# A change to a kernel

A Trainium2 kernel in raw Bass. Each change is traced through the code before it is run; then its result is given, and at the end why.

## The inputs

From the reference program:

~~~python
kernel_name = 'mk_pixart_resid_d1_seqx_r4_12a65c'
~~~

The reference program's inputs, by name, type and shape:

~~~text
x: float32 [16, 256, 512]
ctx_2048: float32 [16, 256, 512]
itok_B_779_1933: int32 [16]
L0_ffn_Wg: float32 [512, 8]
L0_ffn_w1: float32 [8, 512, 2048]
L0_ffn_w2: float32 [8, 2048, 512]
~~~

## The kernel

This version passes the check below. Parts that the changes do not touch are left out, as marked.

~~~python
from contextlib import ExitStack
import concourse.bass as bass
import numpy as np
from concourse import mybir
F32 = mybir.dt.float32
F32R = mybir.dt.float32r
I32 = mybir.dt.int32
U32 = mybir.dt.uint32
ALU = mybir.AluOpType
ACT = mybir.ActivationFunctionType
AX = mybir.AxisListType.X
P = 128
B, CH, D = 16, 256, 512
HEADS = 8
HD = CH // HEADS
HPG = P // HD
G = B * CH // P
S = B * CH
NC4 = D // P
E, TOPK, FF = 8, 2, 2048
# ... lines 21 to 23 left out
NF = FF // P
ROW = 528
# ... lines 26 to 28 left out
STACK = 3 * HD
COPIES = 6
MROWS = 2 * HPG
# ... lines 32 to 37 left out
HP = P // 2
# ... lines 39 to 41 left out
RING = 6
FILLS = CAP // P
LW = 16
KR = 5
def live(g):
    return 0 <= g < G
def pair_in(s):
    return s % 2 == 1 and 0 <= (s - 7) // 2 < B
def late(s):
    return s >= G
def disp_tile(disp, n):
    return disp.rearrange("(e n p) w -> e n p w", e=E, p=P)[n // 2, TB * (n % 2):TB * (n % 2) + TB].rearrange(
        "n p w -> p n w")
def bank_turns():
    s_turn, t_turn = {}, {}
    for s in range(SLOTS):
        for c in range(NC4):
            for i in range(HPG):
                if live(s):
# ... lines 61 to 68 stand in the diff
                    t_turn["vt", s - 1] = len(t_turn) + 1
                if i == 1 and c == 3 and (live(s - 5) or pair_in(s)):
                    s_turn["lp", s] = len(s_turn) + 1
                if i == 1 and c == 1 and live(s - 4):
                    s_turn["r", s - 4] = len(s_turn) + 1
    s_turn["total"] = len(s_turn) + 1
    return s_turn, t_turn
def attention_and_dispatch(nc, x_rows, ctx_rows, klen, wg, out_rows, disp, totals, fill, spare,
                           w1, w2, raw, raw_ld, xin, xin_ld):
    s_turn, t_turn = bank_turns()
    with ExitStack() as stack:
        def sb(name, shape, dt=F32):
            return stack.enter_context(nc.sbuf_tensor(name, shape, dt))
        def sem(name):
            return stack.enter_context(nc.semaphore(name))
        def sems(name, n):
            return [sem(f"{name}{i}") for i in range(n)]
        ident = sb("ident", [P, P])
        ones = sb("ones", [P, P])
        earlier = sb("earlier", [P, P])
        wg_sb = sb("wg_sb", [P, NC4, E])
        klen_i = sb("klen_i", [P, B], I32)
        klen_f = sb("klen_f", [P, B])
        sharp = sb("sharp", [P, B])
        nhalf = sb("nhalf", [P, 1])
        tok_i = sb("tok_i", [P, G], I32)
        tok = sb("tok", [P, G])
        e_i = sb("e_i", [P, E], I32)
        e_f = sb("e_f", [P, E])
        e_row0 = sb("e_row0", [P, E])
        e_cap = sb("e_cap", [P, E])
        spare_i = sb("spare_i", [P, E, FILLS], I32)
        spare_0 = sb("spare_0", [P, E, FILLS])
        spare_f = sb("spare_f", [P, E, FILLS])
        spare_over = sb("spare_over", [P, E, FILLS])
        totals_f = sb("totals_f", [P, E])
        xt = [sb(f"xt{i}", [P, D]) for i in range(4)]
        xres = [sb(f"xres{i}", [P, D]) for i in range(4)]
        ct = [sb(f"ct{i}", [P, D]) for i in range(4)]
# ... lines 108 to 114 stand in the diff
        qlo = [sb(f"qlo{i}", [P, D], F32R) for i in range(2)]
        khi = [sb(f"khi{i}", [P, D], F32R) for i in range(2)]
        klo = [sb(f"klo{i}", [P, D], F32R) for i in range(2)]
# ... lines 118 to 124 stand in the diff
        r_wide = sb("r_wide", [HPG * LW, D // LW])
        r_hl = [sb(f"r_hl{i}", [HPG * LW, 2, D // LW], F32R) for i in range(2)]
        r_rows = [sb(f"r_rows{i}", [MROWS, D], F32R) for i in range(2)]
        to_dims = sb("to_dims", [MROWS, P], F32R)
        dims = sb("dims", [HPG, P])
        x1 = [sb(f"x1_{i}", [P, D]) for i in range(2)]
        st2 = [sb(f"st2_{i}", [P, 12]) for i in range(2)]
        xrow = sb("xrow", [P, RING, ROW])
        x2t = sb("x2t", [P, D])
        lg = [sb(f"lg{i}", [P, 2, E]) for i in range(2)]
        lmax = sb("lmax", [P, 2])
        lexp = sb("lexp", [P, 2, E])
        zsum = sb("zsum", [P, 2])
        zinv = sb("zinv", [P, 2])
        pr = sb("pr", [P, 2, E])
        top = sb("top", [P, 2, 8])
        topi = sb("topi", [P, 2, 8], U32)
        hot = sb("hot", [P, 2, TOPK, E])
        picked = sb("picked", [P, 2, E])
        before = [sb(f"before{i}", [P, 2, E]) for i in range(2)]
        over = sb("over", [P, 2, E])
        place = sb("place", [P, 2, E])
        chosen = sb("chosen", [P, 2, TOPK, E])
        rowf = sb("rowf", [P, 2, TOPK])
        rowd = [sb(f"rowd{i}", [P, 2 * TOPK], I32) for i in range(2)]
        zeros = sb("zeros", [P, 2 * TOPK], I32)
        rowi = [sb(f"rowi{i}", [P, 2 * TOPK], I32) for i in range(2)]
        ps_s = [stack.enter_context(nc.psum_tensor(f"ps_s{i}", [P, D], F32)) for i in range(3)]
        ps_t = [stack.enter_context(nc.psum_tensor(f"ps_t{i}", [P, D], F32)) for i in range(3)]
        ps_o = stack.enter_context(nc.psum_tensor("ps_o", [P, D], F32))
        ps_l = stack.enter_context(nc.psum_tensor("ps_l", [P, D], F32))
        klen_ld = sem("klen_ld"); wg_ld = sem("wg_ld")
        zeroed = sem("zeroed")
# ... lines 158 to 165 stand in the diff
        c_ld = sems("c_ld", 4)
        stack_ld = sems("stack_ld", KR)
        mrow_ld = sems("mrow_ld", KR)
        x1_st = sems("x1_st", 2)
        row_st = sems("row_st", RING)
        stat1 = sem("stat1"); var1 = sem("var1"); veps1 = sem("veps1"); rstd1 = sem("rstd1")
        rs1 = sem("rs1"); q_ready = sem("q_ready")
        qhi_ready = sem("qhi_ready"); khi_ready = sem("khi_ready")
# ... lines 174 to 180 stand in the diff
        dims_made = sem("dims_made"); dims_st = sem("dims_st"); x1_ready = sem("x1_ready")
        stat2 = sem("stat2"); var2 = sem("var2"); veps2 = sem("veps2"); rstd2 = sem("rstd2")
        x2_ready = sem("x2_ready"); zeros_ready = sem("zeros_ready")
        lg_saved = sem("lg_saved")
        total_ready = sem("total_ready"); spare_ready = sem("spare_ready")
        rt = {n: sem("rt_" + n) for n in (
            "lmax", "lexp", "zsum", "zinv", "pr", "top", "topi", "hot", "picked", "start", "before", "counted",
            "over", "place", "chosen", "rowf", "rowd", "rowi", "gate")}
        def by_dim(rows, g):
            return rows[g * P:g * P + P, :].rearrange("(h d) l -> d h l", h=HPG)
        def turns(g, ring):
            return g // ring + 1
        block = stack.enter_context(nc.Block())
        @block.sync
        def _(sp):
# ... lines 196 to 205 stand in the diff
                        sp.wait_ge(q_ready, g - 3)
                    sp.dma_start(xt[g % 4][:], by_dim(x_rows, g)).then_inc(x_ld[g % 4], 16)
                    if g >= 4:
                        sp.wait_ge(t_done, t_turn["vt", g - 4])
                        sp.wait_ge(klo_ready, g - 3)
                    sp.dma_start(ct[g % 4][:], by_dim(ctx_rows, g)).then_inc(c_ld[g % 4], 16)
                if s == -3:
                    sp.dma_start(klen_i[:], klen.rearrange("(a b) -> a b", a=1).to_broadcast([P, B])
                                 ).then_inc(klen_ld, 16)
                    sp.dma_start(wg_sb[:], wg.rearrange("(c p) e -> p c e", p=P)).then_inc(wg_ld, 16)
                if live(s - 3):
                    g = s - 3
                    if g >= 4:
                        sp.wait_ge(x1_ready, g - 3)
                    sp.dma_start(xres[g % 4][:], x_rows[g * P:g * P + P, :]).then_inc(res_ld[g % 4], 16)
                if late(s) and live(s - 3):
                    g = s - 3
                    sp.wait_ge(l_saved, g + 1)
                    if g >= 2:
                        sp.wait_ge(r_whole, g - 1)
                    sp.dma_start(l_wide[g % 2][:], l_sb[g % 2][0:P:HD, :].rearrange("h (c q) -> h c q", c=LW)
# ... lines 227 to 230 left out
                    for part in range(2):
                        sp.dma_start(r_rows[g % 2][HPG * part:HPG * part + HPG, :].bitcast(F32
                                     ).rearrange("h (c q) -> h c q", c=LW),
                                     r_hl[g % 2][:, part, :].bitcast(F32)).then_inc(r_ld[g % 2], 16)
# ... lines 235 to 241 left out
                if live(s + 2):
                    g = s + 2
                    if g >= KR:
                        sp.wait_ge(t_done, t_turn["t", g - KR, NC4 - 1, HPG - 1])
                    sp.wait_ge(khi_ready, g + 1)
                    sp.wait_ge(klo_ready, g + 1)
                    for to, k in ((0, khi), (1, klo), (2, khi)):
                        sp.dma_start(kst[g % KR][HD * to:HD * to + HD].bitcast(F32), k[g % 2][:].bitcast(F32)
                                     ).then_inc(stack_ld[g % KR], 16)
                    sp.wait_ge(qhi_ready, g + 1)
                    sp.wait_ge(qlo_ready, g + 1)
                    for to, q in ((0, qhi), (1, qhi), (2, qlo)):
                        sp.dma_start(qst[g % KR][HD * to:HD * to + HD].bitcast(F32), q[g % 2][:].bitcast(F32)
                                     ).then_inc(stack_ld[g % KR], 16)
            for n in range(2):
                sp.wait_ge(x1_st[n], 16 * (G // 2))
            for r in range(RING):
                sp.wait_ge(row_st[r], turns(G - 1 - (G - 1 - r) % RING, RING) * (16 * TOPK))
            sp.dma_start(xin[:].bitcast(F32), disp_tile(disp, 0)).then_inc(xin_ld, 16)
        @block.gpsimd
        def _(pool):
            nc.gpsimd.memset(nhalf[:], -0.5).then_inc(pool_const, 1)
            nc.gpsimd.memset(zeros[:], 0).then_inc(zeros_ready, 1)
            nc.gpsimd.memset(ident[:], 0.0).then_inc(zeroed, 1)
            nc.gpsimd.memset(ones[:], 1.0).then_inc(zeroed, 1)
            nc.gpsimd.iota(tok_i[:], [[P, G]], base=0, channel_multiplier=1).then_inc(pool_const, 1)
            nc.gpsimd.iota(e_i[:], [[1, E]], base=0, channel_multiplier=0).then_inc(pool_const, 1)
            nc.gpsimd.iota(spare_i[:], [[CAP, E], [P, FILLS]], base=0, channel_multiplier=1).then_inc(pool_const, 1)
            pool.wait_ge(zeroed, 2)
            nc.gpsimd.affine_select(out=ident[:], in_=ident[:], compare_op=ALU.not_equal, fill=1.0, base=0,
                                    pattern=[[-1, P]], channel_multiplier=1).then_inc(pool_const, 1)
            nc.gpsimd.affine_select(out=earlier[:], in_=ones[:], compare_op=ALU.is_gt, fill=0.0, base=0,
                                    pattern=[[1, P]], channel_multiplier=-1).then_inc(pool_const, 1)
            pool.wait_ge(pool_const, 6)
            pool.wait_ge(zeros_ready, 1)
            def residual(g):
                pool.wait_ge(s_free, s_turn["r", g])
                pool.wait_ge(res_ld[g % 4], 16 * turns(g, 4))
                if g >= 2:
                    pool.wait_ge(x1_st[g % 2], 16 * turns(g - 2, 2))
# ... lines 282 to 284 left out
            def dispatch(i):
                pool.wait_ge(rt["rowd"], i + 1)
                pool.wait_ge(rt["gate"], i + 1)
                if i >= 2:
                    for g in (2 * i - 4, 2 * i - 3):
                        pool.wait_ge(row_st[g % RING], turns(g, RING) * (16 * TOPK))
# ... lines 291 to 295 left out
                    for k in range(TOPK):
                        r = (2 * i + half) % RING
                        nc.gpsimd.indirect_dma_start(
                            out=disp[:, :], in_=xrow[:, r, :], in_offset=None,
                            out_offset=bass.IndirectOffsetOnAxis(
                                ap=rowi[i % 2][:, TOPK * half + k:TOPK * half + k + 1].bitcast(U32), axis=0),
                            bounds_check=E * CAP - 1, oob_is_err=False).then_inc(row_st[r], 16)
            def root2(g):
                pool.wait_ge(var2, g + 1)
                nc.gpsimd.tensor_scalar(st2[g % 2][:, 8:9], st2[g % 2][:, 7:8], EPS, None, ALU.add
                                        ).then_inc(veps2, 1)
                pool.wait_ge(veps2, g + 1)
                nc.gpsimd.tensor_tensor(st2[g % 2][:, 9:10], st2[g % 2][:, 8:9], nhalf[:], ALU.pow
                                        ).then_inc(rstd2, 1)
            for s in range(-2, SLOTS):
                if s == 0:
                    nc.gpsimd.memset(dims[:], 0.0).then_inc(dims_made, 1)
                    pool.wait_ge(dims_made, 1)
# ... lines 314 to 327 stand in the diff
                    nc.gpsimd.tensor_scalar(st1[g % 2][:, 8:9], st1[g % 2][:, 7:8], EPS, None, ALU.add
                                            ).then_inc(veps1, 1)
                    pool.wait_ge(veps1, g + 1)
                    nc.gpsimd.tensor_tensor(st1[g % 2][:, 9:10], st1[g % 2][:, 8:9], nhalf[:], ALU.pow
# ... lines 332 to 338 stand in the diff
                    g = s + 2
                    if g >= 2:
                        pool.wait_ge(stack_ld[(g - 2) % KR], turns(g - 2, KR) * (16 * COPIES))
                    pool.wait_ge(khi_ready, g + 1)
                    nc.gpsimd.tensor_tensor(klo[g % 2][:], ct[g % 4][:], khi[g % 2][:].bitcast(F32), ALU.subtract
                                            ).then_inc(klo_ready, 1)
                if live(s - 4) and not late(s):
                    residual(s - 4)
                if pair_in(s - 1):
                    dispatch((s - 8) // 2)
                if live(s - 4) and late(s):
                    residual(s - 4)
                    root2(s - 4)
                if live(s + 2):
                    g = s + 2
                    pool.wait_ge(qhi_ready, g + 1)
                    nc.gpsimd.tensor_tensor(qlo[g % 2][:], qf[:], qhi[g % 2][:].bitcast(F32), ALU.subtract
                                            ).then_inc(qlo_ready, 1)
                if live(s - 4) and not late(s):
                    root2(s - 4)
# ... lines 359 to 370 stand in the diff
        def _(act):
            disp_rows = disp.rearrange("(n p) w -> n p w", p=P)
            def keys_high(g):
                if g >= 2:
                    act.wait_ge(stack_ld[(g - 2) % KR], turns(g - 2, KR) * (16 * COPIES))
                act.wait_ge(c_ld[g % 4], 16 * turns(g, 4))
                nc.scalar.activation(khi[g % 2][:], ct[g % 4][:], ACT.Copy).then_inc(khi_ready, 1)
            for s in range(-2, SLOTS):
                for c in range(NC4):
# ... lines 380 to 386 stand in the diff
                            n = 4 * (s - 2) + c
                            act.wait_ge(t_done, t_turn["t", s - 2, c, i])
                            if i == 0 and n >= 3:
# ... lines 390 to 402 stand in the diff
                            act.wait_ge(t_done, k)
                            if g >= 1:
                                act.wait_ge(s_done, s_turn["lp", s - 1])
                            nc.scalar.activation(x2t[:], ps_t[(k - 1) % 3][:], ACT.Copy).then_inc(t_free, 1)
                        if i == 1 and c == 2 and live(s - 1):
                            g = s - 1
                            k = t_turn["vt", g]
                            act.wait_ge(t_done, k)
                            if g >= 4:
                                act.wait_ge(pv_done, 4 * (g - 3))
                            nc.scalar.activation(vt[g % 4][:].rearrange("p c (h d) -> p c d h", h=HPG),
                                                 ps_t[(k - 1) % 3][:].rearrange("p (c d h) -> p c d h", c=NC4, h=HPG),
                                                 ACT.Copy).then_inc(t_free, 1)
                        if (c, i) == (3, 0) and live(s - 3) and not late(s):
                            g = s - 3
                            act.wait_ge(r_ready, g + 1)
                            if g >= 2:
                                act.wait_ge(s_done, s_turn["r", g - 2])
                            for part in range(2):
                                act.dma_start(r_rows[g % 2][HPG * part:HPG * part + HPG, :].bitcast(F32
                                              ).rearrange("h (c q) -> h c q", c=LW),
                                              r_hl[g % 2][:, part, :].bitcast(F32)).then_inc(r_ld[g % 2], 16)
# ... lines 425 to 432 left out
                    if c == 0 and live(s - 3) and not late(s):
                        g = s - 3
                        act.wait_ge(pv_done, 4 * (g + 1))
                        if g >= 2:
                            act.wait_ge(x1_ready, g - 1)
                        nc.scalar.activation(o_sb[g % 2][:], ps_o[:], ACT.Copy).then_inc(o_saved, 1)
                        if g >= 2:
                            act.wait_ge(l_ld[g % 2], 16 * turns(g - 2, 2))
                        nc.scalar.activation(l_sb[g % 2][:], ps_l[:], ACT.Copy).then_inc(l_saved, 1)
                        act.wait_ge(l_saved, g + 1)
                        if g >= 2:
                            act.wait_ge(r_whole, g - 1)
                        act.dma_start(l_wide[g % 2][:], l_sb[g % 2][0:P:HD, :].rearrange("h (c q) -> h c q", c=LW)
                                      ).then_inc(l_ld[g % 2], 16)
                    if c == 1 and s >= 0 and live(s + 2):
                        keys_high(s + 2)
                    if live(s + 2) and c == (1 if s < 0 else 3):
                        g = s + 2
# ... lines 451 to 466 stand in the diff
        def _(dve):
            def bcast(ap, shape):
                return ap.unsqueeze(len(shape) - 1).to_broadcast(shape)
            def q_stats(g):
                dve.wait_ge(x_ld[g % 4], 16 * turns(g, 4))
                if g >= 2:
                    dve.wait_ge(rs1, g - 1)
                nc.vector.bn_stats(st1[g % 2][:, 0:6], xt[g % 4][:]).then_inc(stat1, 1)
            def q_var(g):
                dve.wait_ge(stat1, g + 1)
                nc.vector.bn_aggr(st1[g % 2][:, 6:8], st1[g % 2][:, 0:6]).then_inc(var1, 1)
            def q_scaled(g):
                dve.wait_ge(rs1, g + 1)
                if g >= 1:
                    dve.wait_ge(qlo_ready, g)
                nc.vector.tensor_scalar(qf[:], xt[g % 4][:], st1[g % 2][:, 6:7], st1[g % 2][:, 10:11],
                                        ALU.subtract, ALU.mult).then_inc(q_ready, 1)
            def x_scaled(g):
                dve.wait_ge(rstd2, g + 1)
                if g >= RING:
                    dve.wait_ge(row_st[g % RING], turns(g - RING, RING) * (16 * TOPK))
# ... lines 488 to 494 stand in the diff
                    for i in range(2):
# ... lines 496 to 512 stand in the diff
                    q_var(s + 2)
# ... lines 514 to 520 stand in the diff
                    for i in range(HPG):
                        if live(s):
                            k = s_turn["s", s, c, i]
                            dve.wait_ge(s_done, k)
                            if c == 0 and i == 0 and s >= 2:
                                dve.wait_ge(nmax_ready, s - 1)
                            nc.vector.tensor_reduce(nmax[s % 2][:, i, c:c + 1], ps_s[(k - 1) % 3][:], AX, ALU.max,
                                                    negate=True).then_inc(s_free, 1)
                        if (c, i) == (0, 0) and pair_in(s):
                            n = (s - 7) // 2 + 1
                            dve.wait_ge(lg_saved, s - 5)
                            if n >= 2:
                                dve.wait_ge(rt["lexp"], 2 * n - 2)
                            nc.vector.tensor_reduce(lmax[:], lg[(n - 1) % 2][:], AX, ALU.max, negate=True
                                                    ).then_inc(rt["lmax"], 1)
                        if (c, i) == (0, 1) and live(s - 5) and late(s):
                            x_scaled(s - 5)
                        if (c, i) == (0, 1) and pair_in(s - 1):
                            n = (s - 8) // 2 + 1
                            dve.wait_ge(rt["place"], n)
                            nc.vector.tensor_tensor(chosen[:], hot[:],
                                                    place[:].unsqueeze(2).to_broadcast([P, 2, TOPK, E]), ALU.mult
# ... lines 543 to 550 left out
                                dve.wait_ge(rt["rowi"], n - 2)
                            nc.vector.tensor_copy(rowd[(n - 1) % 2][:], rowf[:].rearrange("p h k -> p (h k)")
                                                  ).then_inc(rt["rowd"], 1)
                        if (c, i) == (3, 0) and live(s - 4):
                            g = s - 4
                            dve.wait_ge(x1_ready, g + 1)
                            nc.vector.bn_stats(st2[g % 2][:, 0:6], x1[g % 2][:]).then_inc(stat2, 1)
                        if (c, i) == (3, 1) and live(s - 4):
                            g = s - 4
                            dve.wait_ge(stat2, g + 1)
                            nc.vector.bn_aggr(st2[g % 2][:, 6:8], st2[g % 2][:, 0:6]).then_inc(var2, 1)
                        if (c, i) == (0, 3) and live(s - 5) and not late(s):
                            x_scaled(s - 5)
                        if (c, i) == (0, 3) and live(s - 3) and late(s):
                            g = s - 3
                            dve.wait_ge(pv_done, 4 * (g + 1))
                            dve.wait_ge(x1_ready, g - 1)
                            dve.wait_ge(o_saved, g)
                            dve.wait_ge(l_saved, g)
# ... lines 570 to 575 stand in the diff
                            n = (s - 7) // 2 + 1
                            dve.wait_ge(rt["lexp"], 2 * n)
                            nc.vector.reduce_sum(zsum[:], lexp[:], AX).then_inc(rt["zsum"], 1)
                            dve.wait_ge(rt["zsum"], n)
                            nc.vector.reciprocal(zinv[:], zsum[:]).then_inc(rt["zinv"], 1)
                        if (c, i) == (1, 1) and pair_in(s):
                            n = (s - 7) // 2 + 1
                            dve.wait_ge(rt["zinv"], n)
                            nc.vector.tensor_tensor(pr[:], lexp[:], bcast(zinv[:], [P, 2, E]), ALU.mult
                                                    ).then_inc(rt["pr"], 1)
                            dve.wait_ge(rt["pr"], n)
                            for h in range(2):
                                nc.vector.max(top[:, h, :], pr[:, h, :]).then_inc(rt["top"], 1)
                            g = s - 7
                            nc.vector.tensor_scalar(xrow[:, g % RING:g % RING + 2, IDCOL].bitcast(I32),
                                                    tok[:, g:g + 2], 1.0, None, ALU.mult)
                        if (c, i) == (1, 0) and live(s + 2):
                            q_var(s + 2)
                        if (c, i) == (2, 2) and live(s - 3):
                            g = s - 3
                            dve.wait_ge(l_ld[g % 2], 16 * turns(g, 2))
# ... lines 597 to 600 left out
                            if g >= 2:
                                dve.wait_ge(r_ld[g % 2], 32 * turns(g - 2, 2))
# ... lines 603 to 611 left out
                        if (c, i) == (1, 3) and pair_in(s):
                            n = (s - 7) // 2 + 1
                            dve.wait_ge(rt["topi"], n * 2)
                            nc.vector.tensor_tensor(hot[:],
                                                    e_f[:].unsqueeze(1).unsqueeze(1).to_broadcast([P, 2, TOPK, E]),
                                                    topi[:, :, 0:TOPK].unsqueeze(3).to_broadcast([P, 2, TOPK, E]),
# ... lines 618 to 636 left out
                        if (c, i) == (3, 1) and live(s - 5):
# ... lines 638 to 640 left out
                            done = nc.vector.tensor_copy(lg[g // 2 % 2][:, g % 2, :], ps_s[(k - 1) % 3][:, 0:E])
                            done.then_inc(lg_saved, 1)
                        if (c, i) == (3, 1) and pair_in(s):
# ... lines 644 to 647 left out
                            nc.vector.tensor_tensor(over[:], pos, e_cap[:].unsqueeze(1).to_broadcast([P, 2, E]), ALU.is_ge
# ... lines 649 to 665 left out
                        if (c, i) == (3, 3) and live(s):
                            dve.wait_ge(s_free, s_turn["s", s, 3, 3])
                            dve.sem_inc(nmax_done, 1)
# ... lines 669 to 686 left out
        def _(pe):
# ... lines 688 to 691 left out
            def t_bank(k):
                if k > 3:
                    pe.wait_ge(t_free, k - 3)
                return ps_t[(k - 1) % 3]
            def weighted(g, c):
                n = 4 * g + c
                pe.wait_ge(t_free, t_turn["t", g, c, HPG - 1])
                if c == 0:
                    pe.wait_ge(t_free, t_turn["vt", g])
# ... lines 701 to 703 left out
                for h in range(HPG):
                    hd = slice(HD * h, HD * h + HD)
                    nc.tensor.matmul(ps_o[hd, :], vt[g % 4][:, c, hd], probs[n % 3][:, h, :],
                                     start=(c == 0), stop=(c == NC4 - 1))
                for h in range(HPG):
                    hd = slice(HD * h, HD * h + HD)
                    done = nc.tensor.matmul(ps_l[hd, :], ones[:, 0:HD], probs[n % 3][:, h, :],
                                            start=(c == 0), stop=(c == NC4 - 1))
                done.then_inc(pv_done, 1)
            pe.wait_ge(pool_const, 6)
            for s in range(SLOTS):
                for c in range(NC4):
                    for i in range(HPG):
                        cols = slice(P * i, P * i + P)
                        if live(s):
                            if c == 0 and i == 0:
                                pe.wait_ge(stack_ld[s % KR], turns(s, KR) * (16 * COPIES))
                            bank = s_bank(s_turn["s", s, c, i])
                            nc.tensor.matmul(bank[:], qst[s % KR][0:STACK, c, cols], kst[s % KR][0:STACK, c, :],
                                             start=True, stop=True).then_inc(s_done, 1)
                        if live(s - 2):
# ... lines 725 to 743 stand in the diff
                            bank = t_bank(t_turn["x2t", g])
                            for q in range(NC4):
                                done = nc.tensor.transpose(bank[:, P * q:P * q + P], xrow[:, g % RING, P * q:P * q + P],
                                                           ident[:])
                            done.then_inc(t_done, 1)
                        if i == 1 and c == 2 and live(s - 1):
                            g = s - 1
                            pe.wait_ge(c_ld[g % 4], 16 * turns(g, 4))
                            bank = t_bank(t_turn["vt", g])
                            for q in range(NC4):
                                done = nc.tensor.transpose(bank[:, P * q:P * q + P], ct[g % 4][:, P * q:P * q + P], ident[:])
                            done.then_inc(t_done, 1)
                        if i == 1 and c == 3 and (live(s - 5) or pair_in(s)):
                            bank = s_bank(s_turn["lp", s])
                            if pair_in(s):
                                n = (s - 7) // 2 + 1
                                pe.wait_ge(rt["before"], n)
                                pos = bank[:, 2 * E:4 * E]
                                nc.tensor.matmul(pos, earlier[:], picked[:].rearrange("p h e -> p (h e)"),
                                                 start=True, stop=False)
                                done = nc.tensor.matmul(pos, ones[:], before[(n - 1) % 2][:].rearrange("p h e -> p (h e)"),
                                                        start=False, stop=True)
                            if live(s - 5):
                                pe.wait_ge(t_free, t_turn["x2t", s - 5])
                                if s == 5:
                                    pe.wait_ge(wg_ld, 16)
                                for q in range(NC4):
                                    done = nc.tensor.matmul(bank[:, 0:E], x2t[:, P * q:P * q + P], wg_sb[:, q, :],
                                                            start=(q == 0), stop=(q == NC4 - 1))
                            done.then_inc(s_done, 1)
                        if i == 1 and c == 1 and live(s - 4):
                            g = s - 4
                            pe.wait_ge(r_ld[g % 2], 32 * turns(g, 2))
                            if g == 0:
                                pe.wait_ge(dims_st, 32)
                            bank = s_bank(s_turn["r", g])
                            nc.tensor.matmul(bank[:], to_dims[:], r_rows[g % 2][:], start=True, stop=True).then_inc(s_done, 1)
# ... lines 781 to 785 left out
            bank = s_bank(s_turn["total"])
            nc.tensor.matmul(bank[:, 0:E], ones[:], before[B % 2][:, 0, :], start=True, stop=True).then_inc(s_done, 1)
def layer(nc, x, ctx, klen, wg, w1, w2, out, disp):
# ... lines 789 to 791 left out
    with ExitStack() as stack:
        totals = stack.enter_context(nc.sbuf_tensor("totals", [P, E], I32))
        fill = stack.enter_context(nc.sbuf_tensor("fill", [P, ROW], F32))
# ... lines 795 to 797 left out
        xin = stack.enter_context(nc.sbuf_tensor("xin", [P, TB, ROW], F32R))
        xin_ld = stack.enter_context(nc.semaphore("xin_ld"))
        attention_and_dispatch(nc, x_rows, ctx_rows, klen, wg, out_rows, disp, totals, fill, spare, w1, w2, raw, raw_ld,
                               xin, xin_ld)
        experts(nc, w1, w2, out_rows, disp, totals, fill, spare, raw, raw_ld, xin[:].bitcast(F32), xin_ld)
# ... lines 803 to 811 left out
def experts(nc, w1, w2, out_rows, disp, totals, fill, spare, raw, raw_ld, xin, xin_ld):
    N = 2 * E
    with ExitStack() as stack:
        def sb(name, shape, dt=F32):
            return stack.enter_context(nc.sbuf_tensor(name, shape, dt))
        def sem(name):
            return stack.enter_context(nc.semaphore(name))
        ident = sb("ident2", [P, P])
# ... lines 820 to 839 left out
        ps_x = stack.enter_context(nc.psum_tensor("ps_x", [P, T], F32))
        ps_h = [stack.enter_context(nc.psum_tensor(f"ps_h{i}", [P, T], F32)) for i in range(3)]
        ps_y = [stack.enter_context(nc.psum_tensor(f"ps_y{i}", [P, D], F32)) for i in range(TB)]
# ... lines 843 to 884 left out
        def turned_rows(e, first, count, b):
            return disp_e[e, first:first + count, P * b:P * b + P].rearrange("(a j) q -> j a q", j=Q)
        def tail_rows(e, first, count):
            return disp_e[e, first:first + count, D:ROW].rearrange("(b p) w -> p b w", p=P)
# ... lines 889 to 951 left out
        def _(pool):
            nc.gpsimd.memset(zeros[:], 0).then_inc(zeroed, 1)
            nc.gpsimd.memset(y_end[:], 0.0).then_inc(zeroed, 1)
            nc.gpsimd.memset(ident[:], 0.0).then_inc(zeroed, 1)
            pool.wait_ge(zeroed, 3)
            nc.gpsimd.affine_select(out=ident[:], in_=ident[:], compare_op=ALU.not_equal, fill=1.0, base=0,
                                    pattern=[[-1, P]], channel_multiplier=1).then_inc(ident_ready, 1)
# ... lines 959 to 997 left out
            def fill_spare(e):
                for n in range(FILLS):
                    nc.gpsimd.indirect_dma_start(
                        out=disp[:, :], in_=fill[:], in_offset=None,
# ... lines 1002 to 1022 left out
        def _(act):
            def cut(e, i):
                k = PIECES * e + i
                act.wait_ge(raw_ld[k % NRAW], 16 * (k // NRAW + 1))
                nc.scalar.activation(piece(w1hi, w2hi, i), raw_view(raw, k), ACT.Copy).then_inc(w_hi, 1)
            def x_high(n, c):
# ... lines 1029 to 1032 left out
                nc.scalar.activation(xhi[n % 2][:, c, :], (ps_y[c] if n == 0 else ps_x)[:], ACT.Copy).then_inc(xhi_ready, 1)
            def end_high(e, half):
                act.wait_ge(ex_done[half], e + 1)
                nc.scalar.activation(ex[:, :, :, 0, :], ex_rows, ACT.Copy).then_inc(ehi_ready[half], 1)
# ... lines 1037 to 1040 left out
            def end_moved(e, j, q):
# ... lines 1042 to 1045 left out
                nc.scalar.activation(hrow[q % 2], end_bank(2 * e, q)[HP:P, :], ACT.Copy).then_inc(eu_moved, 1)
# ... lines 1047 to 1255 left out
        def _(pe):
            for i in range(WARM):
                nc.tensor.matmul(ps_h[i % 3][:, 0:P], fill[:, 0:P], fill[:, P:2 * P], start=True, stop=True)
            pe.wait_ge(ident_ready, 1)
            def x_turn(c):
                pe.wait_ge(xin_ld, 16)
                for b in range(TB):
                    done = nc.tensor.transpose(ps_y[c][:, P * b:P * b + P], xin[:, b, c:D:NC4], ident[:])
                done.then_inc(x0_done, 1)
            def up(n, f):
# ... lines 1266 to 1274 left out
                for c in range(NC4):
# ... lines 1276 to 1279 left out
                    done = nc.tensor.matmul(to, w1lo[:, c, fs], xhi[n % 2][:, c, :], start=False, stop=(c == NC4 - 1))
                done.then_inc(h_done, 1)
            def down(n, f, blocks=range(TB)):
# ... lines 1283 to 1286 left out
                for b in blocks:
# ... lines 1288 to 1297 left out
                    done = nc.tensor.matmul(ps_y[b][:], hlo[k % 2][:, bs], w2hi[:, f, :], start=False, stop=(f == NF - 1))
                    if f == NF - 1:
                        done.then_inc(y_done, 1)
            def end_up(e, j, q, steps=range(2 * NC4)):
# ... lines 1302 to 1307 left out
                for step in steps:
                    c = step // 2
                    done = nc.tensor.matmul(end_bank(2 * e, q)[:], ex[:, j % 2, c, :, :], (w1hi, w1lo)[step % 2][:, c, D * q:D * q + D],
                                            start=(step == 0), stop=(step == 2 * NC4 - 1))
                if 2 * NC4 - 1 in steps:
                    done.then_inc(eu_done, 1)
            def end_over(e, j, q):
# ... lines 1315 to 1318 left out
                for i in range(NC4):
                    done = nc.tensor.transpose(ps_x[:, HP * i:HP * i + HP], hrow[q % 2][:, P * i:P * i + P],
                                               ident[0:HP, 0:HP])
                done.then_inc(et_done, 1)
            def end_down(e, j, q):
# ... lines 1324 to 1327 left out
                for step in range(2 * NC4):
                    i = step // 2
                    done = nc.tensor.matmul(ps_y[j][:], eh[q % 2][:, i, :, :], (w2hi, w2lo)[step % 2][:, NC4 * q + i, :],
                                            start=(q == 0 and step == 0), stop=(q == NC4 - 1 and step == 2 * NC4 - 1))
                done.then_inc(ed_done, 1)
# ... lines 1333 to 1395 left out
~~~

## The check

Each version is built for the chip and then run in the instruction-level simulator with its race detector on. The run must end, and the outputs must be finite and agree with the reference within bounds. A version can fail by a data race, a semaphore race, a deadlock, NaN or inf, wrong values, a read of memory that it has not written, or a refusal by the build. The simulator fills memory that was never written with NaN and refuses most reads of bytes that still belong to an earlier tile. The race detector takes semaphore waits and drains, with what follows from them, as order. Queue order serves between TensorE's matmuls and transposes, except in the row-tile case below; on another engine it does not order a compute instruction's write after an earlier compute instruction's read, whatever the distance. It also counts as data races, when nothing orders them, two engines on one PSUM bank and 32-partition quadrant, reads included; two matmuls from different row tiles of one tiling mode into one bank and quadrant; and two Pool instructions in which different Q7 cores both read or both write the same 16 partitions, the cores being counted from each operand's start partition. A wait on an engine's compute instruction covers its earlier compute instructions. Most reads of SBUF or PSUM bytes last written under another tensor's name are refused, padding included.

## Change 1, to the kernel above

~~~diff
--- before.py
+++ after.py
@@ -61,8 +61,6 @@
                     s_turn["s", s, c, i] = len(s_turn) + 1
                 if live(s - 2):
                     t_turn["t", s - 2, c, i] = len(t_turn) + 1
-                if i == 1 and c == 1 and live(s - 1):
-                    t_turn["m", s - 1] = len(t_turn) + 1
                 if i == 1 and c == 2 and live(s - 5):
                     t_turn["x2t", s - 5] = len(t_turn) + 1
                 if i == 1 and c == 2 and live(s - 1):
@@ -108,7 +106,6 @@
         qst = [sb(f"qst{i}", [P, HPG, D], F32R) for i in range(KR)]
         kst = [xin[:, :, 0:D] if i == XIN_AT else sb(f"kst{i}", [P, HPG, D], F32R) for i in range(KR)]
         probs = [sb(f"probs{i}", [P, HPG, D]) for i in range(3)]
-        sel = probs[2]
         vt = [sb(f"vt{i}", [P, NC4, P]) for i in range(4)]
         qf = sb("qf", [P, D])
         qhi = [sb(f"qhi{i}", [P, D], F32R) for i in range(2)]
@@ -118,7 +115,7 @@
         st1 = [sb(f"st1_{i}", [P, 12]) for i in range(2)]
         nmax = [sb(f"nmax{i}", [P, NC4, HPG]) for i in range(2)]
         nmax_hl = [sb(f"nmax_hl{i}", [P, NC4, HD]) for i in range(2)]
-        mrow = sb("mrow", [HD, D], F32R)
+        nturn = [sb(f"nturn{i}", [P, NC4, HD]) for i in range(2)]
         o_sb = [sb(f"o_sb{i}", [P, D]) for i in range(2)]
         l_sb = [sb(f"l_sb{i}", [P, D]) for i in range(2)]
         l_wide = [sb(f"l_wide{i}", [HPG * LW, D // LW]) for i in range(2)]
@@ -158,8 +155,7 @@
         pool_const = sem("pool_const")
         dve_const = sem("dve_const")
         sharp_ln = sem("sharp_ln")
-        sel_made = sem("sel_made")
-        sel_st = sem("sel_st")
+        ones_made = sem("ones_made")
         fill_st = sem("fill_st")
         x_ld = sems("x_ld", 4)
         res_ld = sems("res_ld", 4)
@@ -174,7 +170,7 @@
         qlo_ready = sem("qlo_ready"); klo_ready = sem("klo_ready")
         s_done = sem("s_done"); s_free = sem("s_free")
         t_done = sem("t_done"); t_free = sem("t_free")
-        nmax_done = sem("nmax_done"); nmax_hi = sem("nmax_hi"); nmax_ready = sem("nmax_ready")
+        nmax_done = sem("nmax_done"); nmax_hi = sem("nmax_hi"); nmax_ready = sem("nmax_ready"); nmax_turned = sem("nmax_turned")
         pv_done = sem("pv_done"); o_saved = sem("o_saved"); l_saved = sem("l_saved")
         l_ld = sems("l_ld", 2); r_ld = sems("r_ld", 2)
         r_whole = sem("r_whole"); r_hi = sem("r_hi"); r_ready = sem("r_ready")
@@ -196,10 +192,13 @@
             for s in range(-3, SLOTS):
                 if live(s - 1):
                     g = s - 1
-                    sp.wait_ge(t_free, t_turn["m", g])
-                    sp.dma_start(qst[g % KR][STACK:STACK + MROWS, :, :].bitcast(F32),
-                                 mrow[0:MROWS, :].bitcast(F32).unsqueeze(1).to_broadcast([MROWS, HPG, D])
-                                 ).then_inc(mrow_ld[g % KR], 16)
+                    sp.wait_ge(nmax_turned, g + 1)
+                    for a in range(NC4):
+                        for part in range(2):
+                            first = HD * a + HPG * part
+                            sp.dma_start(qst[g % KR][STACK + part:STACK + part + 1, :, :].bitcast(F32).rearrange(
+                                         "o h (i a j) -> o h i a j", i=NC4, a=NC4)[:, :, :, a, :],
+                                         nturn[g % 2][first:first + HPG, :, :]).then_inc(mrow_ld[g % KR], 16)
                 if live(s + 3):
                     g = s + 3
                     if g >= 4:
@@ -314,14 +313,6 @@
                     dims_hd = dims[:].rearrange("p (h d) -> p h d", h=HPG)
                     nc.gpsimd.affine_select(out=dims_hd, in_=dims_hd, compare_op=ALU.not_equal, fill=1.0, base=0,
                                             pattern=[[-1, HPG], [0, HD]], channel_multiplier=1).then_inc(dims_made, 1)
-                    pool.wait_ge(dve_const, 1)
-                    for part in range(2):
-                        if part:
-                            pool.wait_ge(sel_made, 1)
-                        nc.gpsimd.affine_select(out=sel[STACK:P], in_=sel[STACK:P], compare_op=ALU.not_equal, fill=1.0,
-                                                base=-HPG * part, pattern=[[-1, HPG], [0, D]],
-                                                channel_multiplier=1).then_inc(sel_made, 1)
-                    pool.wait_ge(sel_made, 2)
                 if live(s + 2):
                     g = s + 2
                     pool.wait_ge(var1, g + 1)
@@ -332,7 +323,7 @@
                                             ).then_inc(rstd1, 1)
                     pool.wait_ge(rstd1, g + 1)
                     if g == 0:
-                        pool.wait_ge(dve_const, 3)
+                        pool.wait_ge(dve_const, 2)
                     nc.gpsimd.tensor_tensor(st1[g % 2][:, 10:11], st1[g % 2][:, 9:10], sharp[:, g // 2:g // 2 + 1],
                                             ALU.mult).then_inc(rs1, 1)
                 if live(s + 2):
@@ -359,12 +350,16 @@
                 if live(s):
                     pool.wait_ge(nmax_done, s + 1)
                     if s >= 2:
-                        pool.wait_ge(t_done, t_turn["m", s - 2])
+                        pool.wait_ge(nmax_turned, s - 1)
                     nc.gpsimd.tensor_copy(nmax_hl[s % 2][:, :, 0:HPG].bitcast(F32R), nmax[s % 2][:]
                                           ).then_inc(nmax_hi, 1)
                     pool.wait_ge(nmax_hi, s + 1)
-                    nc.gpsimd.tensor_tensor(nmax_hl[s % 2][:, :, HPG:MROWS], nmax[s % 2][:],
+                    nc.gpsimd.tensor_tensor(nmax_hl[s % 2][:, :, HPG:MROWS].bitcast(F32R), nmax[s % 2][:],
                                             nmax_hl[s % 2][:, :, 0:HPG], ALU.subtract).then_inc(nmax_ready, 1)
+                if 0 <= s < KR:
+                    pool.wait_ge(nmax_ready, s + 1)
+                    nc.gpsimd.memset(kst[s][STACK:STACK + 2].bitcast(F32), 1.0).then_inc(ones_made, 1)
+                    pool.wait_ge(ones_made, s + 1)
             for r in range(RING):
                 pool.wait_ge(row_st[r], turns(G - 1 - (G - 1 - r) % RING, RING) * (16 * TOPK))
         @block.scalar
@@ -380,7 +375,7 @@
                     if c == 0 and s < 0:
                         keys_high(s + 2)
                     if s == -2 and c == 0:
-                        act.wait_ge(dve_const, 2)
+                        act.wait_ge(dve_const, 1)
                         nc.scalar.activation(sharp[:], klen_f[:], ACT.Ln).then_inc(sharp_ln, 1)
                     for i in range(HPG):
                         if live(s - 2):
@@ -390,13 +385,6 @@
                                 act.wait_ge(pv_done, n - 2)
                             k = t_turn["t", s - 2, c, i]
                             nc.scalar.activation(probs[n % 3][:, i, :], ps_t[(k - 1) % 3][:], ACT.Exp).then_inc(t_free, 1)
-                        if i == 1 and c == 1 and live(s - 1):
-                            g = s - 1
-                            k = t_turn["m", g]
-                            act.wait_ge(t_done, k)
-                            if g >= 1:
-                                act.wait_ge(mrow_ld[(g - 1) % KR], 16 * turns(g - 1, KR))
-                            nc.scalar.activation(mrow[:], ps_t[(k - 1) % 3][0:HD, :], ACT.Copy).then_inc(t_free, 1)
                         if i == 1 and c == 2 and live(s - 5):
                             g = s - 5
                             k = t_turn["x2t", g]
@@ -451,16 +439,12 @@
                         act.wait_ge(q_ready, g + 1)
                         nc.scalar.activation(qhi[g % 2][:], qf[:], ACT.Copy).then_inc(qhi_ready, 1)
                 if s == 0:
-                    act.wait_ge(sel_made, 2)
-                    for i in range(KR):
-                        act.dma_start(kst[i][STACK:STACK + MROWS].bitcast(F32), sel[STACK:STACK + MROWS]
-                                      ).then_inc(sel_st, 16)
                     act.wait_ge(dims_made, 2)
                     for part in range(2):
                         act.dma_start(to_dims[HPG * part:HPG * part + HPG, :].bitcast(F32), dims[:]).then_inc(dims_st, 16)
                 if 1 <= s <= FILLS // 2:
                     if s == 1:
-                        act.wait_ge(dve_const, 5)
+                        act.wait_ge(dve_const, 4)
                     for n in (2 * s - 2, 2 * s - 1):
                         act.dma_start(disp_rows[n], fill[:]).then_inc(fill_st, 16)
         @block.vector
@@ -488,7 +472,6 @@
                 nc.vector.tensor_scalar(xrow[:, g % RING, 0:D], x1[g % 2][:], st2[g % 2][:, 6:7],
                                         st2[g % 2][:, 9:10], ALU.subtract, ALU.mult).then_inc(x2_ready, 1)
             dve.wait_ge(klen_ld, 16)
-            nc.vector.memset(sel[:], 0.0).then_inc(dve_const, 1)
             nc.vector.tensor_copy(klen_f[:], klen_i[:]).then_inc(dve_const, 1)
             for s in range(-2, SLOTS):
                 if s == -1:
@@ -496,17 +479,17 @@
                         nc.vector.memset(nmax_hl[i][:], 0.0)
                     nc.vector.memset(xrow[:, :, IDCOL:ROW], 0.0)
                     nc.vector.memset(fill[:], 0.0).then_inc(dve_const, 1)
-                    dve.wait_ge(dve_const, 4)
+                    dve.wait_ge(dve_const, 3)
                     nc.vector.memset(fill[:, IDCOL:IDCOL + 1].bitcast(I32), S).then_inc(dve_const, 1)
                     dve.wait_ge(pool_const, 6)
                     nc.vector.tensor_copy(tok[:], tok_i[:])
                     nc.vector.tensor_copy(spare_0[:], spare_i[:])
                     nc.vector.tensor_copy(e_f[:], e_i[:]).then_inc(dve_const, 1)
-                    dve.wait_ge(dve_const, 6)
+                    dve.wait_ge(dve_const, 5)
                     nc.vector.tensor_scalar(e_row0[:], e_f[:], float(CAP), None, ALU.mult)
                     nc.vector.tensor_scalar(e_cap[:], e_f[:], float(CAP), float(CAP), ALU.mult, ALU.add)
                     nc.vector.memset(before[0][:, 0, :], 0.0).then_inc(dve_const, 1)
-                    dve.wait_ge(dve_const, 7)
+                    dve.wait_ge(dve_const, 6)
                     nc.vector.tensor_copy(before[0][0:1, 0, :], e_row0[0:1, :]).then_inc(rt["start"], 1)
                 if s < 0:
                     q_stats(s + 2)
@@ -514,7 +497,7 @@
                     if s == -2:
                         dve.wait_ge(sharp_ln, 1)
                         nc.vector.tensor_scalar(sharp[:], sharp[:], SCALE, None, ALU.mult).then_inc(dve_const, 1)
-                        dve.wait_ge(dve_const, 3)
+                        dve.wait_ge(dve_const, 2)
                     q_scaled(s + 2)
                     continue
                 for c in range(NC4):
@@ -570,6 +553,12 @@
                             dve.wait_ge(l_ld[g % 2], 16 * turns(g - 2, 2))
                             nc.vector.tensor_copy(l_sb[g % 2][:], ps_l[:]).then_inc(l_saved, 1)
                             nc.vector.tensor_copy(o_sb[g % 2][:], ps_o[:]).then_inc(o_saved, 1)
+                        if (c, i) == (0, 2) and live(s - 1):
+                            g = s - 1
+                            dve.wait_ge(nmax_ready, g + 1)
+                            if g >= 2:
+                                dve.wait_ge(mrow_ld[(g - 2) % KR], (16 * 2 * NC4) * turns(g - 2, KR))
+                            nc.vector.transpose(nturn[g % 2][:], nmax_hl[g % 2][:]).then_inc(nmax_turned, 1)
                         if (c, i) == (0, 1) and live(s + 2):
                             q_stats(s + 2)
                         if (c, i) == (1, 0) and pair_in(s):
@@ -725,19 +714,12 @@
                             g = s - 2
                             cols = slice(P * c, P * c + P)
                             if c == 0 and i == 0:
-                                pe.wait_ge(mrow_ld[g % KR], 16 * turns(g, KR))
-                                if g == 0:
-                                    pe.wait_ge(sel_st, 16 * KR)
+                                pe.wait_ge(mrow_ld[g % KR], (16 * 2 * NC4) * turns(g, KR))
+                                if g < KR:
+                                    pe.wait_ge(ones_made, g + 1)
                             bank = t_bank(t_turn["t", g, c, i])
-                            nc.tensor.matmul(bank[:], kst[g % KR][0:STACK + MROWS, i, cols],
-                                             qst[g % KR][0:STACK + MROWS, i, :], start=True, stop=True).then_inc(t_done, 1)
-                        if i == 1 and c == 1 and live(s - 1):
-                            g = s - 1
-                            pe.wait_ge(nmax_ready, g + 1)
-                            bank = t_bank(t_turn["m", g])
-                            for q in range(NC4):
-                                done = nc.tensor.transpose(bank[0:HD, P * q:P * q + P], nmax_hl[g % 2][:, q, :], ident[:])
-                            done.then_inc(t_done, 1)
+                            nc.tensor.matmul(bank[:], kst[g % KR][0:STACK + 2, i, cols],
+                                             qst[g % KR][0:STACK + 2, i, :], start=True, stop=True).then_inc(t_done, 1)
                         if i == 1 and c == 2 and live(s - 5):
                             g = s - 5
                             pe.wait_ge(x2_ready, g + 1)
~~~

### Trace

**Step 1. Hunks in order.**
- `bank_turns`: the `"m"` entries leave `t_turn`, so later ps_t turns renumber.
- Buffers: the `sel` alias of `probs[2]` goes. `mrow` [32,512] goes. `nturn` comes, 2 × [128,4,32] F32.
- Semaphores: `sel_made` and `sel_st` go. `ones_made` and `nmax_turned` come.
- SP: one broadcast DMA of `mrow` into `qst` rows 96..103 becomes eight DMAs from `nturn` into rows 96 and 97.
- Pool: the `sel` selects go, `dve_const` 3 becomes 2, the `nmax_hl` guard becomes `nmax_turned`, the low part is written as F32R, and rows 96..97 of `kst[s]` get a memset.
- ACT: the `mrow` copy and the `sel` DMAs go; `dve_const` waits drop by one.
- DVE: the `sel` memset goes, waits drop by one, and a transpose is added at (0,2).
- PE: the `m` transposes go, the contraction is 98 rows instead of 104, and there are new waits on `mrow_ld` and `ones_made`.

**Step 2. Turn numbering.** Is the order in `bank_turns` still the order of PE and ACT? For each (s,c,i) the table counts `t`, then `x2t`, then `vt`. PE issues the same three in that order, and ACT frees them in that order. `t_bank` waits `t_free >= k-3` with k from the same table. Both the PE write of `m` and the ACT free of `m` are gone, so the counts match.

**Step 3. Layout of the maxima.** `nmax[s % 2][:, i, c:c + 1]` holds head c for query 128i+p. `nmax_hl[p, i, h]` is the high part and `nmax_hl[p, i, 4+h]` the low part. The Trainium skill's VectorE page says its transpose works on independent 32×32 blocks. Flattened, the operand is [128,128], so `nturn[32a+r, i, j] = nmax_hl[32a+j, i, r]`.

With a=2, part=1: `first` = 64+4 = 68, and `nturn[68+h, i, j]` is the low part of head h, query 128i+64+j. The destination `[:, :, :, a, :]` is row 97, head h, column 128i+32·2+j. That is the same query and head. Over a=0..3 all 512 columns of each of the four heads are written, so rows 96 and 97 are complete.

The source steps partitions only in dim 0, and the destination stays in one partition. Shapes [1,4,4,32] and [4,4,32] both hold 512 elements; `kst[...]` from `k[g % 2][:]` already pairs [32,4,512] with [128,512].

**Step 4. The arithmetic.** Old: eight selected rows per head, of which two were nonzero. New: `qst` row 96 carries head i's high part and row 97 its low part, each multiplied by 1.0 from `kst`. The sum is equal. Formerly ACT's F32R output `mrow` rounded the low part; now `nmax_hl[s % 2][:, :, HPG:MROWS].bitcast(F32R)` does it on Pool. The high part was already written as F32R, and the transpose and the DMAs only move values.

**Step 5. The ones.** Who writes `kst` rows 96..97 before PE reads them? Pool at s=0..4 writes `kst[s][STACK:STACK + 2]`; PE for g<5 waits `ones_made >= g+1`. For g=5, `kst[0]` keeps its rows, because the stack DMAs write rows 0..95 only. The view of `xin` among the `kst` is the same tensor, so no name changes.

The memset starts at partition 96, so core 0 is counted for partitions 96..111, where core 6 works in full-height instructions. The preceding `pool.wait_ge(nmax_ready, s + 1)` covers earlier Pool writes and the following `ones_made` wait holds later ones. The final load of `xin` on SP follows `row_st`, whose DMAs Pool issues after those waits. Is an F32 memset on bytes read as F32R legal? DMAs wrote the same bytes under `bitcast(F32)`, which does not settle a compute engine; the Trainium skill does not say, and 1.0 is exact.

**Step 6. `nmax_hl` and `nmax`.** Pool at s writes `nmax_hl[s%2]` after `nmax_turned >= s-1`, which is the transpose of g=s-2. At s=2 this asks for 1, g=0. The transpose at DVE slot s waits `nmax_ready >= s`. The pad columns come from DVE's memset at s=-1; `dve.wait_ge(s_free, ...)`, then `nmax_done`, then Pool, then `nmax_ready` orders it before the transpose reads it.

**Step 7. `nturn` and `mrow_ld`.** Each turn gives 8·16 = 128, and `16 * 2 * NC4` = 128. DVE at g=2 waits `mrow_ld[0] >= 128` before overwriting `nturn[0]`. At g=7 it waits `mrow_ld[0] >= 256`, the load of g=5.

Could increments of g=5 meet the wait for g=0? SP issues them in iteration 6, after `nmax_turned >= 6`, and after iteration 3 waited `t_done` for the last `t` of g=0. PE's wait for g=0 and DVE's wait at g=2 both lie before that. The same `t_done` wait protects rows 96..97 of `qst[0]` from being overwritten while PE still reads them.

**Step 8. Deadlock.** DVE now blocks early, at slot s (0,2), on Pool's iteration s-1. What does that iteration need?
- `var1` for s+1: DVE slot s-1, (1,0).
- `khi_ready` and `qhi_ready` for s+1: ACT slot s-1.
- `var2` for s-5: DVE slot s-1, (3,1).
- `nmax_done` s: the end of DVE slot s-1.

ACT and PE in slot s-1 need `mrow_ld` of g=s-3, sent in SP iteration s-2 after DVE slot s-2. Nothing printed points past (0,2) of slot s. `q_stats(s+2)` at (0,1) needs SP iteration s-1, whose first wait is for the transpose of g=s-2, done in slot s-1. The last transpose, slot 32, waits `nmax_ready >= 32`, given by Pool iteration 31. The exact places of `q_scaled` and of the x1 store are left out; nothing printed puts them later than this.

**Step 9. Removed waits.** `t_free` of `m` gave SP order over ACT. SP's other operations carry waits of their own: `q_ready`, `t_done` of `vt`, `klo_ready`, `khi_ready`, `qlo_ready`. PE lost `nmax_ready`; its remaining reads wait on `x2_ready`, `r_ld`, `rt["before"]` and `t_free`, among others. `probs[2]` is no longer a DMA source, so ACT's first exp into it has nothing to wait for.

**Step 10. `dve_const`.** New sequence: klen_f 1, sharp 2, fill 3, IDCOL 4, e_f 5, before 6. Waits: ACT's Ln 1, Pool 2, DVE 2, 3, 5, 6, ACT's fill 4. Each is the old number less one.

**Step 11. Space and operands.** SBUF shrinks by 2048 and grows by 1024 bytes per partition. The transpose has both sides in SBUF with dimensions that are multiples of 32, from partition 0. The memset starts at partition 96 with two rows. PE contracts partitions 0..97. All within the rules printed.

**Step 12. Weighing.** No fault was found. The riskiest new access is the set of eight DMAs reading `nturn[g % 2]` while DVE reuses it two groups later; `dve.wait_ge(mrow_ld[(g - 2) % KR], (16 * 2 * NC4) * turns(g - 2, KR))` closes it. The remaining doubt is a builder rule on the F32 memset or on the 3-D transpose. The forecast is that the version passes.

Verdict before the run: it passes the check (chance of passing: 83 in 100).

### Result

The version passed the check.

## Why change 1 passed

A near version failed with a data race:

~~~text
RaceCondition: Serialization hazard (Pool instruction with Q7 core 6 writing SBUF partitions 96-111 then Pool instruction with Q7 core 0 writing SBUF partitions 96-111): the earlier instruction is Pool instruction #33 and engine Pool is only synchronized with Pool instructions through #32 when the current instruction issues; two Q7 cores both reading, or both writing, the same 16 SBUF partitions at the same time can corrupt data and hang the Pool engine (seen on trn2 hardware). Make the Pool engine wait for the earlier instruction's completion before it issues the current one.
Earlier instruction:
[cut]
~~~

From that version to this one:

~~~diff
--- before.py
+++ after.py
@@ -358,5 +358,7 @@
                                             nmax_hl[s % 2][:, :, 0:HPG], ALU.subtract).then_inc(nmax_ready, 1)
                 if 0 <= s < KR:
+                    pool.wait_ge(nmax_ready, s + 1)
                     nc.gpsimd.memset(kst[s][STACK:STACK + 2].bitcast(F32), 1.0).then_inc(ones_made, 1)
+                    pool.wait_ge(ones_made, s + 1)
             for r in range(RING):
                 pool.wait_ge(row_st[r], turns(G - 1 - (G - 1 - r) % RING, RING) * (16 * TOPK))
~~~

The riskiest new access is the Pool memset of `kst[s][STACK:STACK + 2]`, two rows starting at partition 96. Cores are counted from the operand's start partition, so core 0 writes partitions 96-111. The instruction just before it, the `tensor_tensor` with `ALU.subtract` into `nmax_hl[s % 2][:, :, HPG:MROWS]`, covers all 128 partitions, and there core 6 writes 96-111. Pool's queue order does not keep two cores apart; only a completed wait or an explicit drain does.

`pool.wait_ge(nmax_ready, s + 1)` before the memset closes the leading side, and `pool.wait_ge(ones_made, s + 1)` after it closes the side towards the next Pool instruction.

The near version lacked exactly these two lines. Its message names core 6 writing partitions 96-111 and then core 0 writing the same ones, with Pool synchronized only through #32 when #33 is the earlier instruction. That order, full-height write first, fits the missing `nmax_ready` wait; the earlier instruction is likely the low-part subtract, since the listing is cut. The missing trailing wait would expose the memset to the next full-height Pool write; that half is not shown by the message. The rule comes from the check and the message.

On a chip. No chip run of this version is shown, and a pass in the simulator leaves that open.

The trace in hindsight. The forecast was right. Step 5 decided it: it counted core 0 against core 6 on partitions 96..111 and quoted both waits that the near version lacked.

Step 7 holds at "after iteration 3 waited `t_done` for the last `t` of g=0". In SP, `if live(s + 2)` with `g >= KR` reaches g=5 at s=3, and that wait names `t_turn["t", g - KR, NC4 - 1, HPG - 1]`, g=0, so the iteration number itself recounts correctly; the step stands. 

The pass settles, for the build, the doubts of steps 5 and 12 on the F32 memset of the F32R tensor and on the 3-D transpose. Step 8 rested partly on left-out lines, namely where `q_scaled` and the x1 store stand; the run shows no deadlock.

To carry over. When a change adds a Pool instruction whose operand starts at a partition other than 0, count its Q7 cores from that start and check for a completion wait both after the Pool instruction before it and before the Pool instruction after it.
